# A change to a kernel

A Trainium2 kernel in raw Bass. Each change is traced through the code before it is run; then its result is given, and at the end why.

## The inputs

From the reference program:

~~~python
kernel_name = 'mk_macaron_d2_jaxref_r8_d2c130'
~~~

The reference program's inputs, by name, type and shape:

~~~text
L0_attn_x: float32 [8, 512, 128]
L0_attn_W_in: float32 [400, 128]
L0_attn_conv_w: float32 [384, 4]
L0_attn_conv_b: float32 [384]
L0_attn_A_param: float32 [16]
L0_attn_dt_bias: float32 [16]
L0_attn_W_out: float32 [128, 128]
L0_ffn_w_gate: float32 [8, 128]
L0_ffn_W1: float32 [8, 128, 512]
L0_ffn_b1: float32 [8, 512]
L0_ffn_W2: float32 [8, 512, 128]
L0_ffn_b2: float32 [8, 128]
L1_attn_W_q: float32 [128, 128]
L1_attn_W_k: float32 [128, 128]
L1_attn_W_v: float32 [128, 128]
L1_ffn_wqkv: float32 [2, 128, 1536]
L1_ffn_q_scale: float32 [2, 64]
L1_ffn_k_scale: float32 [2, 64]
L1_ffn_wo: float32 [2, 512, 128]
L1_ffn_ln_g: float32 [2, 128]
L1_ffn_ln_b: float32 [2, 128]
L1_ffn_w1: float32 [2, 128, 682]
L1_ffn_b1: float32 [2, 682]
L1_ffn_w2: float32 [2, 341, 128]
L1_ffn_b2: float32 [2, 128]
~~~

## The kernel

This version passes the check below. Parts that the changes do not touch are left out, as marked.

~~~python
import math
from contextlib import ExitStack
import numpy as np
import concourse.bass as bass
from concourse import mybir
F32 = mybir.dt.float32
F32R = mybir.dt.float32r
BF16 = mybir.dt.bfloat16
ALU = mybir.AluOpType
ACT = mybir.ActivationFunctionType
AX = mybir.AxisListType
P = 128
# ... lines 13 to 30 left out
TOP = 2
HALVES = 2
NH_SEQ = NB // HALVES
CAP = NB * T
GROUP = 4
# ... lines 36 to 38 left out
RING = 4
# ... lines 40 to 42 left out
PAIRS = TOP * NB * T
# ... lines 44 to 63 left out
        engines = (self.nc.tensor, self.nc.scalar, self.nc.vector, self.nc.gpsimd)
# ... lines 65 to 127 left out
    def take(self, eng, n, src, b, after=None):
# ... lines 129 to 164 left out
def moe_phase(nc, m, app, w, route, x_sorted, y_tokens, x_in_hbm, consts):
    XB, UB, GB, YB = 0, [1, 2], [3, 4], [5, 6]
    TURN, SB, CB, BACK = (0, 1, 2, 3, 5, 6), (4, 7), 6, (7, 0)
    ROUND = RING * GROUP
    NR, ODD = NTILE // ROUND, NTILE % ROUND
    ahead = lambda q, upto: q % GROUP == 1 and (upto == ROUND or q // GROUP + 1 < upto // GROUP)
    PART = 2
    SCALED = [(0, 1), (1, NH_SEQ), (NH_SEQ, NB)]
    MOST = NH_SEQ * TT
# ... lines 174 to 177 left out
    with Phase(nc) as c:
# ... lines 179 to 181 left out
        xs = sb("xs", [P, RING, GROUP, WIDE])
        goal = sb("goal", [P, NTILE], mybir.dt.uint32)
        xh, xl = sb("xh", [P, 2, GROUP, P], F32R), sb("xl", [P, 2, GROUP, P], F32R)
# ... lines 185 to 187 left out
        y = bench[:, 4 * T:].rearrange("p (i d) -> p i d", i=ROUND)
# ... lines 189 to 195 left out
        y_out = [c.zero_sem(f"{name}_y_out{i}") for i in range(ROUND)]
# ... lines 197 to 203 left out
        chosen, before = sb("chosen", [P, PAD + MOST, NE], BF16), sb("before", [P, 2, PAD + MOST, NE], BF16)
# ... lines 205 to 211 left out
        prior, ends = one_row("prior", [NE, NE]), one_row("ends", [NE])
        spent, vals, early = one_row("spent", [LATE, NE]), one_row("vals", [NE]), sb("early", [1, NE + 1])
        over = spent[:].rearrange("o h s e -> o (h s e)")[:, :HALVES * NE * CAP // P].rearrange("o (h e s) -> o h e s", h=HALVES, e=NE)
# ... lines 215 to 224 left out
        if first:
            tokens = bench[:].rearrange("p (s d) -> p s d", d=P)
            raw1 = [route.xt[:, k, NH_SEQ:, :, :].rearrange("q n t d -> q (n t d)")[:, :NE // 2 * T].rearrange("q (e t) -> q e t", t=T)
# ... lines 228 to 247 left out
        def _(pe):
# ... lines 249 to 260 left out
            def score(b):
                if first:
                    pe.wait_ge(kept, START + b + 1)
                for t in range(TT):
                    at = (b % NH_SEQ * TT + t) * NE
                    mm = pe.matmul(m.ps[:, SB[b // NH_SEQ], at:at + NE], m.x[:, b * T + t * P:b * T + (t + 1) * P], w.gate_c[:],
# ... lines 267 to 277 left out
            def turn_x(i, k):
                pe.wait_ge(x_in[k % RING], START + 16 * GROUP * (i + k // RING + 1))
                pe.wait_ge(split, START + RING * i + k)
                for t in range(GROUP):
                    tr = pe.transpose(m.ps[:, XB, t * P:(t + 1) * P], xs[:, k % RING, t, :P], m.ident[:])
                tr.then_inc(x_turned, 1)
            def up(i, q, e):
                if q % GROUP == 0:
                    pe.wait_ge(split, START + RING * i + q // GROUP + 1)
                pe.wait_ge(biased, START + ROUND * i + q - 1)
                cols = bass.ds(e * T, T)
                flat = lambda t: t[:].rearrange("p e t -> p (e t)")[:, cols]
                k, t = q // GROUP, q % GROUP
                mm3(pe, m.ps[:, UB[q % 2], :], (xh[:, k % 2, t, :], xl[:, k % 2, t, :]),
                    (flat(w.w1h), flat(w.w1l))).then_inc(up_done, 1)
            def turn_g(i, q):
                pe.wait_ge(gelued, START + ROUND * i + q + 1)
                pe.wait_ge(gl_done, START + ROUND * i + q - 1)
# ... lines 296 to 298 left out
            def down(i, q, e):
                pe.wait_ge(gl_done, START + ROUND * i + q + 1)
                pe.wait_ge(y_done, START + ROUND * i + q - 1)
# ... lines 302 to 308 left out
            def round_of(i, first=False, upto=ROUND):
                es = held(nc, mybir.EngineType.PE, route.owner, ROUND * i, upto + GROUP, NE - 1)
                for q in range(upto):
                    up(i, q, es[q + GROUP])
                    if ahead(q, upto):
                        turn_x(i, q // GROUP + 1)
                    if q >= 2 or not first:
                        turn_g(i, q - 2)
                    if q >= 3 or not first:
                        down(i, q - 3, es[q - 3 + GROUP])
# ... lines 319 to 332 left out
            else:
                for b in range(NH_SEQ):
                    score(b)
                turn(1)
                for b in range(NH_SEQ, NB):
# ... lines 338 to 355 left out
            es = held(nc, mybir.EngineType.PE, route.owner, NTILE, GROUP, NE - 1)
            turn_g(NR, ODD - 2)
            down(NR, ODD - 3, es[GROUP - 3])
            turn_g(NR, ODD - 1)
            down(NR, ODD - 2, es[GROUP - 2])
            down(NR, ODD - 1, es[GROUP - 1])
            pe.wait_ge(split, START + NTILE // GROUP)
# ... lines 363 to 370 left out
        def _(act):
# ... lines 372 to 376 left out
            def deviations(b):
                act.wait_ge(meaned, START + b + 1)
                for t in range(TT):
                    at = b * TT + t
                    sq = act.activation(squares[b % NH_SEQ][:, t, :], source(b)[:, t, :], ACT.Square, bias=nmean[:, at:at + 1],
# ... lines 382 to 420 left out
            for b in range(1, NH_SEQ):
# ... lines 422 to 424 left out
            if first:
                for b in range(NH_SEQ, NB):
                    keep(b)
                double(0)
            else:
                for b in range(1, NH_SEQ):
                    double(b)
            for b in range(NH_SEQ, NB):
                deviations(b)
            scales(2)
            if first:
                for b in range(1, NH_SEQ):
                    double(b)
                weight_uppers()
            for b in range(NH_SEQ, NB):
# ... lines 440 to 444 left out
            def gelu(i, q):
                act.wait_ge(biased, START + ROUND * i + q + 1)
                act.wait_ge(g_turned, START + ROUND * i + q - 1)
                act.activation(g[:, q % 2, :, :].rearrange("p k d -> p (k d)"), pre[:, q % 2, :], ACT.Gelu).then_inc(gelued, 1)
            def upper(i, q):
                act.wait_ge(g_turned, START + ROUND * i + q + 1)
                act.wait_ge(down_done, START + ROUND * i + q - 1)
                act.activation(gh[:, q % 2, :, :].rearrange("p k d -> p (k d)"), m.ps[:, GB[q % 2], :],
                               ACT.Copy).then_inc(gh_done, 1)
            def round_of(i, first=False, upto=ROUND):
                for q in range(upto):
                    if ahead(q, upto):
                        keep_x(i, q // GROUP + 1)
# ... lines 458 to 477 left out
        def _(dve):
# ... lines 479 to 492 left out
            def gates(i):
                lo, hi = i * NH_SEQ, (i + 1) * NH_SEQ
# ... lines 495 to 500 left out
            def select(i):
                lo, hi, n = i * NH_SEQ, (i + 1) * NH_SEQ, MOST
# ... lines 503 to 546 left out
            def positions(i):
                lo, hi, n = i * NH_SEQ, (i + 1) * NH_SEQ, MOST
# ... lines 549 to 559 left out
            def marks(h):
                lo, hi = h * NH_SEQ, (h + 1) * NH_SEQ
# ... lines 562 to 566 left out
            def tables():
# ... lines 568 to 600 left out
                step(dve.tensor_copy(route.rows[:, GROUP:GROUP + EARLY], row[:, 0, :EARLY]), False)
                step(dve.tensor_copy(route.rows[:, GROUP + EARLY:], row[:, 1, :]), False)
                step(dve.tensor_copy(route.owner[:, GROUP:GROUP + EARLY], owner[:, 0, :EARLY]), False)
                dve.tensor_copy(route.owner[:, GROUP + EARLY:], owner[:, 1, :]).then_inc(tabled, 1)
# ... lines 605 to 617 left out
            step(dve.memset(route.owner[:, :GROUP], 0), False)
            step(dve.memset(route.rows[:, :GROUP], 0), False)
# ... lines 620 to 624 left out
            if first:
# ... lines 626 to 629 left out
                dve.tensor_copy(m.blank[:, P:P + 1], m.ids[:, PAIRS // P:]).then_inc(blanked, 1)
# ... lines 631 to 640 left out
            if first:
                for b in range(NH_SEQ, NB):
                    means(b)
            else:
                for b in range(1, NH_SEQ):
                    means(b)
            positions(1)
            for b in range(1, NH_SEQ):
# ... lines 649 to 651 left out
            else:
                for b in range(NH_SEQ, NB):
                    means(b)
            tables()
            dve.memset(m.x[:, NB * T:], 0.0)
            if first:
                weight_lowers()
                dve.wait_ge(lo_done, START + 2 * len(parts))
            marks(1)
            for b in range(NH_SEQ, NB):
                norms(b)
            scale_gaps()
            shares()
            if first:
                dve.wait_ge(bias_in, START + 32)
            def keep_x(i, k):
                dve.wait_ge(xh_done, START + RING * i + k + 1)
                dve.tensor_copy(goal[:, bass.ds(ROUND * i + GROUP * k, GROUP)], xs[:, k % RING, :, P]).then_inc(aimed, 1)
                dve.tensor_tensor(xl[:, k % 2, :, :].rearrange("p t d -> p (t d)"), m.ps[:, XB, :],
                                  xh[:, k % 2, :, :].rearrange("p t d -> p (t d)"), ALU.subtract).then_inc(split, 1)
            def bias(i, q, e):
                dve.wait_ge(up_done, START + ROUND * i + q + 1)
                dve.wait_ge(gelued, START + ROUND * i + q - 1)
                dve.tensor_tensor(pre[:, q % 2, :], m.ps[:, UB[q % 2], :], w.b1[:, bass.ds(e * T, T)], ALU.add).then_inc(biased, 1)
            def lower(i, q):
                dve.wait_ge(gh_done, START + ROUND * i + q + 1)
                dve.tensor_tensor(gl[:, q % 2, :, :].rearrange("p k d -> p (k d)"), m.ps[:, GB[q % 2], :],
                                  gh[:, q % 2, :, :].rearrange("p k d -> p (k d)"), ALU.subtract).then_inc(gl_done, 1)
            def keep_y(i, q, e):
                dve.wait_ge(down_done, START + ROUND * i + q + 1)
                if not isinstance(i, int) or i > 0:
                    dve.wait_ge(y_out[q], 16 * i)
                dve.tensor_tensor(y[:, q % ROUND, :], m.ps[:, YB[q % 2], :P], w.b2[:, bass.ds(e * P, P)], ALU.add).then_inc(y_copied, 1)
                dve.wait_ge(y_copied, START + ROUND * i + q + 1)
                dve.tensor_tensor(y[:, q % ROUND, :], m.ps[:, YB[q % 2], P:2 * P], y[:, q % ROUND, :], ALU.add).then_inc(y_done, 1)
            def round_of(i, first=False, upto=ROUND):
                es = held(nc, mybir.EngineType.DVE, route.owner, ROUND * i, upto + GROUP, NE - 1)
                for q in range(upto):
                    if q >= 4 or not first:
                        keep_y(*((i, q - 4) if q >= 4 else (i - 1, ROUND + q - 4)), es[q])
                    bias(i, q, es[q + GROUP])
                    if ahead(q, upto):
                        keep_x(i, q // GROUP + 1)
                    if q >= 2 or not first:
                        lower(i, q - 2)
            keep_x(0, 0)
            round_of(0, first=True)
            round_of(1)
            with dve.Fori(0, NR - 2) as b:
                round_of(b + 2)
            round_of(NR, upto=ODD)
            es = held(nc, mybir.EngineType.DVE, route.owner, NTILE, GROUP, NE - 1)
            keep_y(NR, ODD - 4, es[0])
            lower(NR, ODD - 2)
            keep_y(NR, ODD - 3, es[1])
            lower(NR, ODD - 1)
            keep_y(NR, ODD - 2, es[2])
            keep_y(NR, ODD - 1, es[3])
            def add(n):
                dve.wait_ge(back, START + n + 1)
                xb = m.x[:, n * T:(n + 1) * T]
                dve.tensor_tensor(xb, m.ps[:, BACK[n % 2], :], xb, ALU.add).then_inc(x_done, 1)
            for n in range(NB):
                dve.wait_ge(m.y_in[n], 16 * (app + 1))
                dve.wait_ge(first_done, START + n + 1)
                for t in range(TT):
                    sm = dve.scalar_tensor_tensor(out=acc[:, n % 2, t, :], in0=route.yg[:, n, 1, t, :], scalar=route.share[:, n, 1, t:t + 1],
                                                  in1=acc[:, n % 2, t, :], op0=ALU.mult, op1=ALU.add)
                sm.then_inc(summed, 1)
                if n >= 1:
                    add(n - 1)
            add(NB - 1)
        @block.gpsimd
        def _(pool):
            def send_x(n, k, t):
                pool.indirect_dma_start(
                    x_sorted[:, :], bass.IndirectOffsetOnAxis(ap=route.index[:, n, k, t:t + 1], axis=0),
                    route.xt[:, k, n, t, :], None).then_inc(scattered[n // NH_SEQ], 16)
            def send_y(q):
                pool.wait_ge(aimed, START + q // GROUP + 1)
                pool.wait_ge(y_done, START + q + 1)
                pool.indirect_dma_start(
                    y_tokens[:, :], bass.IndirectOffsetOnAxis(ap=goal[:, q:q + 1], axis=0),
                    y[:, q % ROUND, :], None, bounds_check=PAIRS - 1, oob_is_err=False).then_inc(y_out[q % ROUND], 16)
            pool.wait_ge(scored, START + NB)
            pool.wait_ge(indexed, START + 1)
            pool.wait_ge(marked, START + 1)
            for n in range(NH_SEQ):
                pool.wait_ge(normed, START + n + 1)
                for t in range(TT):
                    send_x(n, 0, t)
                pool.wait_ge(doubled, START + n + 1)
                for t in range(TT):
                    send_x(n, 1, t)
            pool.wait_ge(scattered[0], 16 * TOP * TT * NH_SEQ)
            pool.wait_ge(indexed, START + HALVES)
            pool.wait_ge(marked, START + 2)
            sent = 0
            for n in range(NH_SEQ, NB):
                if n >= NH_SEQ + 2:
                    for q in range(GROUP):
                        send_y(sent + q)
                    sent += GROUP
                pool.wait_ge(doubled, START + n + 1)
                for k in range(TOP):
                    for t in range(TT):
                        send_x(n, k, t)
                pool.wait_ge(scattered[1], 16 * TOP * TT * (n - NH_SEQ + 1))
            for q in range(sent, NTILE):
                send_y(q)
        @block.sync
        def _(sp):
            def load(n, at):
                if n == EARLY // GROUP:
                    sp.wait_ge(scattered[1], 16 * TOP * TT * (NB - NH_SEQ))
                    sp.wait_ge(m.tail_out, 16 * NE * (app + 1))
                if n >= RING:
                    sp.wait_ge(x_turned, START + n - RING + 1)
                    sp.wait_ge(aimed, START + n - RING + 1)
                for t in range(GROUP):
                    sp.dma_start(xs[:, n % RING, t, :], x_sorted[bass.ds(at[t], P), :]).then_inc(x_in[n % RING], 16)
            def rows_of(n):
                return held(nc, mybir.EngineType.SP, route.rows, GROUP * (n + 1), GROUP, ROWS - P)
            def results():
                for i in range(ROUND):
                    sp.wait_ge(y_out[i], 16 * len(range(i, NTILE, ROUND)))
                for n in range(NB):
                    sp.dma_start(route.yg[:, n, :, :, :].rearrange("q k t d -> q (k t) d"),
                                 y_tokens[n * TOP * T:(n + 1) * TOP * T, :].rearrange("(s p) d -> p s d", p=P)).then_inc(m.y_in[n], 16)
            LAST = NTILE // GROUP
            if first:
                sp.dma_start(m.ident[:], consts["ident"]).then_inc(ident_in, 16)
                for b in range(NB):
                    sp.dma_start(tokens[:, b * TT:(b + 1) * TT, :], x_in_hbm[b].rearrange("(t p) d -> p t d", p=P)).then_inc(tok_in[b], 16)
                for i, e in enumerate(parts):
                    sp.dma_start(raw1_of(e), consts["L0_ffn_W1"][e].rearrange("e d h -> d e h")).then_inc(w1_in[i], 16)
                    for k in range(e.start, e.stop):
                        sp.dma_start(raw2_of(slice(k, k + 1))[:, 0, :, :], consts["L0_ffn_W2"][k].rearrange("(k p) d -> p k d", p=P)).then_inc(w2_in[i], 16)
                sp.dma_start(w.b2[:], consts["b2_flat"].to_broadcast([P, NE * P])).then_inc(bias_in, 16)
                sp.dma_start(w.b1[:], consts["b1_flat"].to_broadcast([P, NE * T])).then_inc(bias_in, 16)
                sp.wait_ge(blanked, START + 3)
                sp.dma_start(x_sorted[NE * REGION:, :], m.blank[:]).then_inc(spare_out, 16)
            sp.wait_ge(tailed, START + 1)
            at = held(nc, mybir.EngineType.SP, tails, 0, NE, ROWS - P)
            for e in range(NE):
                sp.dma_start(x_sorted[bass.ds(at[e], P), :], m.blank[:]).then_inc(m.tail_out, 16)
            if first:
                sp.wait_ge(spare_out, START + 16)
                sp.wait_ge(lo_done, START + 2 * len(parts))
            sp.wait_ge(tabled, START + 1)
            sp.wait_ge(scattered[0], 16 * TOP * TT * NH_SEQ)
            for n in range(LAST):
                load(n, rows_of(n))
            results()
            for k in range(RING):
                sp.wait_ge(x_in[k], START + 16 * GROUP * len(range(k, LAST, RING)))
def moe_route(nc, c):
    route = Mem()
    sb = lambda n, s, d=F32: c.enter_context(nc.sbuf_tensor(f"route_{n}", s, d))
    route.index, route.share = sb("index", [P, NB, TOP, TT], mybir.dt.uint32), sb("share", [P, NB, TOP, TT])
    route.owner, route.rows = sb("owner", [1, NTILE + GROUP], mybir.dt.int32), sb("rows", [1, NTILE + GROUP], mybir.dt.int32)
    route.pool = sb("pool", [P, PAIRS // P * WIDE])
    route.yg = route.pool[:, :PAIRS].rearrange("q (n k t d) -> q n k t d", n=NB, k=TOP, d=P)
    route.xt = route.pool[:].rearrange("q (k n t d) -> q k n t d", k=TOP, n=NB, d=WIDE)
    return route
def moe_weights(nc, c):
    w = Mem()
    sb = lambda n, s, d=F32: c.enter_context(nc.sbuf_tensor(n, s, d))
    w.w1h, w.w1l = sb("w1h", [P, NE, T], F32R), sb("w1l", [P, NE, T], F32R)
    w.w2 = sb("w2", [P, NE, HC, 2, P], F32R)
    w.b1, w.gate, w.gate_c = sb("b1", [P, NE * T]), sb("w_gate", [P, NE]), sb("gate_c", [P, NE])
    w.b2 = sb("b2", [P, NE * P])
    return w
def ssm_phase(nc, m, ins, route):
    with Phase(nc) as c:
        sb = lambda n, s, d=F32: c.enter_context(nc.sbuf_tensor(f"ssm_{n}", s, d))
        sem = lambda n: c.sem(f"ssm_{n}")
        DTB, ZB = 2, 3
        CONV = (4, 5, 7)
        XB = [4, 5]
        WAYS = 2
        lns = [Norm(nc, c, m, "ssm_ln0", 0, 1, own=False), Norm(nc, c, m, "ssm_ln1", 6, ZB, own=False)]
        way = lambda b: (lns[b % WAYS], b // WAYS)
        w_in = sb("w_in", [P, 3 * P])
        w_dt, w_dtx = sb("w_dt", [P, 2 * P - NH]), sb("w_dtx", [P, P])
        w_out = sb("w_out", [P, P])
# ... lines 838 to 1218 left out
    A, K, S, O, V, F, G = 0, 1, 2, 4, 5, 6, 7
# ... lines 1220 to 1904 left out
def constants():
# ... lines 1906 to 1910 left out
    blocks = np.arange(PAIRS // P).reshape(NB, TOP, TT).transpose(1, 0, 2).reshape(-1)
    k["ids"] = (np.append(blocks, PAIRS // P)[None, :] * P + np.arange(P)[:, None]).astype(np.float32)
    k["order"] = np.tile((NE - e).astype(np.float32), (P, 1))
    k["low"] = np.triu(np.ones((P, P), np.float32), 1)
    k["before"] = np.tile((e[None, :] < e[:, None]).astype(np.float32), (P, 1, 1))
# ... lines 1916 to 1930 left out
    later = np.where((key <= q + WIN) & (key >= q), 0.0, MASKED)
# ... lines 1932 to 1948 left out
def build(nc, ins, out):
    with ExitStack() as c:
# ... lines 1951 to 1954 left out
        m.eps, m.before = sb("eps", [P, 1]), sb("before", [P, NE, NE])
# ... lines 1956 to 1958 left out
        m.order = sb("order", [P, NE])
        m.blank, m.ids = sb("blank", [P, WIDE]), sb("ids", [P, PAIRS // P + 1])
        x_sorted = nc.dram_tensor("x_sorted", [ROWS, WIDE], F32)
        y_tokens = nc.dram_tensor("y_tokens", [PAIRS + P, P], F32)
# ... lines 1963 to 2025 left out
~~~

## The check

Each version is built for the chip and then run in the instruction-level simulator with its race detector on. The run must end, and the outputs must be finite and agree with the reference within bounds. A version can fail by a data race, a semaphore race, a deadlock, NaN or inf, wrong values, a read of memory that it has not written, or a refusal by the build. The simulator fills memory that was never written with NaN and refuses most reads of bytes that still belong to an earlier tile. The race detector takes semaphore waits and drains, with what follows from them, as order. Queue order serves between TensorE's matmuls and transposes, except in the row-tile case below; on another engine it does not order a compute instruction's write after an earlier compute instruction's read, whatever the distance. It also counts as data races, when nothing orders them, two engines on one PSUM bank and 32-partition quadrant, reads included; two matmuls from different row tiles of one tiling mode into one bank and quadrant; and two Pool instructions in which different Q7 cores both read or both write the same 16 partitions, the cores being counted from each operand's start partition. A wait on an engine's compute instruction covers its earlier compute instructions. Most reads of SBUF or PSUM bytes last written under another tensor's name are refused, padding included.

## Change 1, to the kernel above

~~~diff
--- before.py
+++ after.py
@@ -732,7 +732,7 @@
                 pool.wait_ge(y_done, START + q + 1)
                 pool.indirect_dma_start(
                     y_tokens[:, :], bass.IndirectOffsetOnAxis(ap=goal[:, q:q + 1], axis=0),
-                    y[:, q % ROUND, :], None, bounds_check=PAIRS - 1, oob_is_err=False).then_inc(y_out[q % ROUND], 16)
+                    y[:, q % ROUND, :], None).then_inc(y_out[q % ROUND], 16)
             pool.wait_ge(scored, START + NB)
             pool.wait_ge(indexed, START + 1)
             pool.wait_ge(marked, START + 1)
~~~

### Trace

1. The single hunk is in `send_y`: the indirect scatter of `y[:, q % ROUND, :]` into `y_tokens` loses `bounds_check=PAIRS - 1, oob_is_err=False`. Source, index slice `goal[:, q:q + 1]`, both waits and the increment on `y_out[q % ROUND]` stay. The places touched are `y_tokens` in DRAM, the indices in `goal`, and which rows are really written.

2. Which indices did the bound drop? Those above PAIRS - 1. `goal` is filled by `dve.tensor_copy(goal[:, ...], xs[:, k % RING, :, P])`, so it is column P of each row of `x_sorted`. For blank rows that column comes from `m.blank[:, P:P + 1]`, copied from `m.ids[:, PAIRS // P:]`. In `constants()`, `ids` there is `(PAIRS // P) * P + p`, which is PAIRS + p on partition p. So blank row p carries PAIRS + p, from PAIRS to PAIRS + 127.

3. Do these go out of bounds now? `y_tokens = nc.dram_tensor("y_tokens", [PAIRS + P, P], F32)` has rows 0 to PAIRS + 127. Index PAIRS + 127 is the last row, so every blank row has a place. The values are integers held exactly in fp32 at any plausible size here. No out-of-bounds access follows.

4. Can the spare rows reach an output? `results()` loads `y_tokens[n * TOP * T:(n + 1) * TOP * T, :]` for n up to NB - 1; the end is TOP * NB * T = PAIRS. Rows from PAIRS up are never loaded there, so values stay right whatever lands in them.

5. Is an index repeated inside one scatter? A tail is one DMA of `m.blank` to `x_sorted[bass.ds(at[e], P), :]`, so blank row j of a tail holds PAIRS + j. A tile of P consecutive rows taking one piece of a tail sees distinct ids, and a tile read from the blank block at `x_sorted[NE * REGION:, :]` sees each of the 128 once. No duplicate shows within one DMA.

6. Do two scatters share rows? Each expert's tail begins with blank row 0, so a partly filled last tile of any expert writes PAIRS, PAIRS + 1, and so on. Any tile taken from the spare block writes all 128. With several experts, several scatters therefore write row PAIRS. Before the change all of these were skipped; real token rows are unique pair ids.

7. What orders two such scatters? For q = 0, 1: Pool waits `aimed` ≥ START + 1 and `y_done` ≥ START + 1, issues; then `y_done` ≥ START + 2, issues again. Neither wait names `y_out`. These are DVE increments, and they say nothing about the first DMA landing. The Trainium skill's DMA page states that two DMAs through one engine are not ordered, and that only the full completion semaphore shows that data has landed.

8. Does another chain close it? `keep_y` holds `dve.wait_ge(y_out[q], 16 * i)` before reusing slot q. With ROUND = 16, `y_done` for tile 16 follows the completion of tile 0's scatter; for tile 20, that of tile 4. So tiles 16 or more apart are ordered through the `y` slot, while tiles 1 to 15 apart are not ordered by it. The final tiles, issued by `for q in range(sent, NTILE): send_y(q)`, have the same gap. Neighbouring experts' last tiles, or successive spare tiles, can readily lie within 15.

9. Would the detector see actual rows? The code issues many `send_x` scatters into `x_sorted` with no wait between them, and early loads read `x_sorted` after `scattered[0]` while second-half scatters run. That version passes, so a whole-tensor footprint is excluded. Either the real rows count, in which case rows from PAIRS up collide, or writes through indices are not compared; the printed lines do not decide which. How `route.rows` lays out the tiles is left out too.

10. No buffer, PSUM bank or semaphore count is altered: each scatter still adds 16, so the `results()` waits still end. Build legality holds, since `send_x` uses the same call without a bound.

11. The finding is a write-write overlap on the spare rows of `y_tokens` between unordered scatters. Bounds, values and hangs are closed by the tensor's extra P rows, the loads that end at PAIRS and the unchanged increments. The forecast is a data race; the remaining doubt is whether index-driven DRAM rows are compared.

Verdict before the run: it fails with a data race (chance of passing: 36 in 100).

### Result

The version failed with a data race.

~~~text
RaceCondition: Single-core race (core 0)
WRITE(y_tokens) without proper synchronization with prior op WRITE(y_tokens) that updates moe0_y_out11 to 32, but this WRITE only waited on moe0_y_out11 >= 16. Both are SDMA packets (numbered per (queue, engine) ring, over the whole run, in the order their producers registered them): prior is packet #91 on SWDGE queue 0 (qPoolDynamic) engine 15; current is packet #96 on SWDGE queue 0 (qPoolDynamic) engine 6: different SDMA engines of one queue, and nothing but a waited semaphore orders packets across engines. Remedy: wait the earlier DMA's semaphore before issuing the later one, or keep every  [cut]
Prior Instruction I-5286 :  PL DMACopy out=[dt.float32@y_tokens_set:[[128, 8320], [1, 128]]] in=[dt.float32@moe0_bench_set+3456:[[4096, 128], [1, 128]], dt.uint32@moe0_goal_set+27:[[72, 128], [1, 1]], R[Pool_last_index_5284]] queue=qPoolDynamic mode=Copy oob_is_err=True cce_op=AluOpType.bypass single_packet=False ant_dge_precooked=False  update:S[moe0_y_out11]+=16
Current Instruction I-5311 :  PL DMACopy out=[dt.float32@y_tokens_set:[[128, 8320], [1, 128]]] in=[dt.float32@moe0_bench_set+2048:[[4096, 128], [1, 128]], dt.uint32@moe0_goal_set+32:[[72, 128], [1, 1]], R[Pool_last_index_5309]] queue=qPoolDynamic mode=Copy oob_is_err=True cce_op=AluOpType.bypass single_packet=False ant_dge_precooked=False  update:S[moe0_y_out0]+=16
~~~

## Trying a fix

Steps 6 to 8 found this: tiles 27 (`goal` + 27, `moe0_y_out11` to 32) and 32 (`goal` + 32) write shared spare `y_tokens` rows on engines 15 and 6. A repair must wait for each scatter before issuing the next; the message is cut inside its remedy.

~~~diff
--- before.py
+++ after.py
@@ -731,4 +731,6 @@
                 pool.wait_ge(aimed, START + q // GROUP + 1)
                 pool.wait_ge(y_done, START + q + 1)
+                if q > 0:
+                    pool.wait_ge(y_out[(q - 1) % ROUND], 16 * ((q - 1) // ROUND + 1))
                 pool.indirect_dma_start(
                     y_tokens[:, :], bass.IndirectOffsetOnAxis(ap=goal[:, q:q + 1], axis=0),
~~~

Before tile 32 the wait is `y_out[15]` at 32, and the wait before tile 28 already covered tile 27 at 32 on `y_out[11]`, so all scatters form one chain. The next increment of a waited semaphore belongs to a scatter issued later on Pool, so the counts stay exact. Each awaited scatter is already issued, which excludes a deadlock. No space is added. The small remaining risk is a second fault on the spare rows across phases, in left-out code. Chance of passing: 91 in 100.

The patched version passed the check.

The pass confirms that a wait between consecutive `send_y` scatters ends the race; the patched version was not run on a chip. It cures the fault with more order than needed: scatters of real rows alone wait too and lose their overlap. "A repair must wait for each scatter before issuing the next" is false: only scatters that share a row need order, and spare rows of their own for each tile would also do. That takes more than other ids in `m.blank`, since the one `m.blank` is copied to every tail; it was not tried. The dropped bound stays dropped.

## Why change 1 failed

The rule is in the message, and the Trainium skill's DMA page agrees: sharing a queue does not order DMAs on different engines; waiting on the earlier DMA's semaphore before issuing the later one does. Before the change, the bound skipped the spare rows, so scatters in flight together wrote only distinct pair rows. The message does not name the shared row, but the version before the change differs by the bound alone and passed, so it is a spare one.

On a chip the spare rows' contents would be undefined, but `results()` loads rows below PAIRS only, so no output is likely harmed; not run.

The trace in hindsight. The forecast was right, by the right cause. Steps 6 to 8 decided it, and they hold for the two reported tiles.

Step 9 left open whether writes through indices are compared. The result settles that: the checker reports individual SDMA packets, #91 and #96, although each instruction's printed operand spans all of `y_tokens`. Step 8's guess that close tiles both hold blank rows rested partly on the left-out layout of `route.rows`; the result bears it out for the two reported tiles. The patched version passed with the bound still absent, so the missing order between scatters was the fault, not the writes to the spare rows as such.

To carry over. When a bound that skips rows is dropped from an indirect scatter, list the destinations it used to skip, and check whether scatters in flight together now share them, even where the tensor has room and nobody reads those rows.
